# A change to a kernel

A Trainium2 kernel in Tile for eight cores. Each change is traced through the code before it is run; then its result is given, and at the end why.

## The inputs

From the reference program:

~~~python
kernel_name = 'mk_prb_d1_jaxref_r8_3b02d2'
~~~

The reference program's inputs, by name, type and shape, before any split over the cores:

~~~text
L0_attn_hidden_states: bfloat16 [2, 512, 512]
L0_attn_in_proj_w: bfloat16 [18560, 512]
L0_attn_conv_w: bfloat16 [10240, 1, 4]
L0_attn_conv_b: bfloat16 [10240]
L0_attn_dt_bias: bfloat16 [128]
L0_attn_A_log: bfloat16 [128]
L0_attn_D: bfloat16 [128]
L0_attn_norm_weight: bfloat16 [8192]
L0_attn_out_proj_w: bfloat16 [512, 8192]
L0_ffn_W: bfloat16 [512, 512]
L0_ffn_b: bfloat16 [512]
L0_ffn_A: bfloat16 [8, 512, 16]
L0_ffn_B: bfloat16 [8, 16, 512]
L0_ffn_p_scores: bfloat16 [8]
~~~

## The kernel

This version passes the check below.

~~~python
import ml_dtypes
import numpy as np
import concourse.bass as bass
from concourse import mybir
ALLC = ("core_a", "core_b", "hbm")
F32 = mybir.dt.float32
BF = mybir.dt.bfloat16
F16 = mybir.dt.float16
AL = mybir.AluOpType
AF = mybir.ActivationFunctionType
AX = mybir.AxisListType
def input_shard_spec():
    return {
        "L0_attn_dt_bias": (ALLC,),
        "L0_attn_A_log": (ALLC,),
        "L0_attn_D": (ALLC,),
        "L0_attn_norm_weight": (ALLC,),
        "L0_attn_out_proj_w": (None, ALLC),
    }
def _consts():
    P = 128
    i = np.arange(P)
    ident = np.eye(P, dtype=np.float32)
    tri = (i[:, None] <= i[None, :]).astype(np.float32)
    low = (i[:, None] > i[None, :]).astype(np.float32)
    tau = (i % 32) // 4
    hh = i % 4
    live = tau < 4
    m01 = -((tau % 2 == 1) & live).astype(np.float32)
    m2 = 0 * m01
    mA = (tau < 2).astype(np.float32)
    mB = ((tau >= 2) & live).astype(np.float32)
    dA = np.stack([mA * (hh == h) for h in range(4)], 1)
    dB = np.stack([mB * (hh == h) for h in range(4)], 1)
    emask = (i[:, None] // 16 == np.arange(8)[None, :]).astype(np.float32)
    cols = np.concatenate([m01[:, None], m2[:, None], mA[:, None], mB[:, None], dA, dB], 1)
    sel = np.zeros((P, 4, 64), np.float32)
    for p in range(P):
        for c in range(4):
            sel[p, c, 16 * c + p % 16] = 1.0
    f = np.concatenate([ident, tri, low, np.ones((P, P)), cols, np.full((P, 2), -0.5), np.full((P, 2), 0.5), emask, np.full((P, 4), -0.5)], 1).astype(np.float32)
    b = np.concatenate([ident, sel.reshape(P, 256), -32768.0 * low], 1).astype(ml_dtypes.bfloat16)
    return f, b
def kernel(tc, ins, outs):
    nc = tc.nc
    GR = [list(range(8))]
    hid = ins["L0_attn_hidden_states"]
    win = ins["L0_attn_in_proj_w"]
    cw = ins["L0_attn_conv_w"]
    cbias = ins["L0_attn_conv_b"]
    wout = ins["L0_attn_out_proj_w"]
    out = outs[0]
    xf = hid.rearrange("b t d -> (b t) d")
    outf = out.rearrange("b (c R a) o -> b c R a o", c=4, R=8)
    pid = nc.partition_id()
    from contextlib import ExitStack
    with ExitStack() as st:
        cst = st.enter_context(tc.sbuf_pool(name="cst", bufs=1))
        mid = st.enter_context(tc.sbuf_pool(name="mid", bufs=1))
        ps = st.enter_context(tc.psum_pool(name="ps", bufs=1))
        def mm(dtype=F32, n=512):
            return ps.tile([128, n], dtype, name="mm", tag="mm", bufs=2)
        flip = [0]
        def ep(dtype=F32, n=512):
            flip[0] = (flip[0] + 1) % 3
            return (mm, cp, cp)[flip[0]](dtype, n)
        def cp(dtype=F32, n=512):
            return ps.tile([128, n], dtype, name="cp", tag="cp", bufs=4)
        st.enter_context(tc.manual_schedule(engines={mybir.EngineType.Pool, mybir.EngineType.Activation, mybir.EngineType.DVE, mybir.EngineType.SP}))
        early = tc.sbuf_pool(name="early", bufs=1)
        wk = early.__enter__()
        cf, cb = _consts()
        cbt = cst.tile([128, cb.shape[1]], BF, name="cbt")
        nc.sync.dma_start(cbt[:], nc.inline_tensor(cb, name="cb_tab")[:])
        xa = wk.tile([128, 8, 512], BF, name="xa")
        for c in range(4):
            nc.scalar.dma_start(xa[:, 2 * c:2 * c + 2], xf[c * 256:(c + 1) * 256, :].rearrange("(c p) d -> p c d", p=128))
        prow = wk.tile([16, 512], BF, name="prow")
        prb = wk.tile([32, 128], BF, name="prb")
        wbc = cst.tile([128, 4, 256], BF, name="wbc")
        nc.sync.dma_start_transpose(wbc[:, :, 0:128], win[bass.ds(pid * 128 + 16384, 128), :])
        nc.sync.dma_start_transpose(wbc[:, :, 128:256], win[bass.ds(pid * 128 + 17408, 128), :])
        wdt = cst.tile([128, 4, 16], BF, name="wdt")
        nc.sync.dma_start_transpose(wdt[:], win[bass.ds(pid * 16 + 18432, 16), :])
        nc.scalar.dma_start(prow[0:8, :], cw[bass.ds(pid * 1024, 1024)].rearrange("(t p) o k -> t (p o k)", p=128))
        nc.scalar.dma_start(prow[8:9, :], cw[bass.ds(pid * 128 + 8192, 128)].rearrange("(t p) o k -> t (p o k)", p=128))
        nc.scalar.dma_start(prow[9:10, :], cw[bass.ds(pid * 128 + 9216, 128)].rearrange("(t p) o k -> t (p o k)", p=128))
        nc.scalar.dma_start(prb[0:8, :], cbias[bass.ds(pid * 1024, 1024)].rearrange("(t p) -> t p", p=128))
        nc.scalar.dma_start(prb[8:9, :], cbias[bass.ds(pid * 128 + 8192, 128)].unsqueeze(0))
        nc.scalar.dma_start(prb[9:10, :], cbias[bass.ds(pid * 128 + 9216, 128)].unsqueeze(0))
        nc.scalar.dma_start(prb[10:18, :], ins["L0_attn_norm_weight"][:].rearrange("(t p) -> t p", p=128))
        cft = cst.tile([128, cf.shape[1]], F32, name="cft")
        nc.gpsimd.dma_start(cft[:], nc.inline_tensor(cf, name="cf_tab")[:])
        dtb = cst.tile([128, 16], BF, name="dtb")
        nc.gpsimd.dma_start(dtb[:], ins["L0_attn_dt_bias"][:].unsqueeze(0).to_broadcast([128, 16]))
        alb = cst.tile([128, 16], BF, name="alb")
        nc.gpsimd.dma_start(alb[:], ins["L0_attn_A_log"][:].unsqueeze(0).to_broadcast([128, 16]))
        dsk = cst.tile([128, 16], BF, name="dsk")
        nc.gpsimd.dma_start(dsk[:], ins["L0_attn_D"][:].unsqueeze(0).to_broadcast([128, 16]))
        whs = cst.tile([128, 4, 1024], BF, name="whs")
        wgt = cst.tile([128, 4, 1024], BF, name="wgt")
        for q in range(2):
            nc.sync.dma_start_transpose(wgt[:, :, 512 * q:512 * q + 512], win[bass.ds(pid * 1024 + 512 * q, 512), :])
        for q in range(2):
            nc.sync.dma_start_transpose(whs[:, :, 512 * q:512 * q + 512], win[bass.ds(pid * 1024 + (8192 + 512 * q), 512), :])
        wo = cst.tile([128, 8, 512], BF, name="wo")
        nc.sync.dma_start_transpose(wo[:], wout[:, :])
        identf, trif, lowf, onesf = (cft[:, k * 128:(k + 1) * 128] for k in range(4))
        col = lambda k: cft[:, 512 + k:513 + k]
        emask = cft[:, 528:536]
        neghalf = cft[:, 536:540]
        identb = cbt[:, 0:128]
        sel = cbt[:, 128:384].rearrange("p (c m) -> p c m", c=4)
        hpad = mid.tile([128, 16, 516], BF, name="hpad")
        nc.vector.memset(hpad[:, :, 0:3], 0.0)
        aexp = cst.tile([128, 16], F32, name="aexp")
        nc.scalar.activation(aexp[:], alb[:], AF.Exp)
        maskr = cbt[:, 384:512].unsqueeze(1).to_broadcast([128, 4, 128])
        xT = cst.tile([128, 4, 1024], BF, name="xT")
        def lnstats(srcs):
            n = len(srcs)
            mv = wk.tile([128, 4, 2], F32, name="mv", bufs=2)
            for j, src in enumerate(srcs):
                s6 = wk.tile([128, 6], F32, name="s6", bufs=2)
                nc.vector.bn_stats(s6[:], src)
                nc.vector.bn_aggr(mv[:, j], s6[:])
            rs = wk.tile([128, 4], F32, name="rs", bufs=2)
            nc.vector.tensor_single_scalar(rs[:, 0:n], mv[:, 0:n, 1], 1e-5, op=AL.add)
            nc.gpsimd.tensor_tensor(rs[:, 0:n], rs[:, 0:n], neghalf[:, 0:n], AL.pow)
            return mv, rs
        def lnorm(srcs, stats, dsts, evac):
            mv, rs = stats
            res = []
            for j, src in enumerate(srcs):
                xn = wk.tile([128, 512], BF, name="xn", bufs=2)
                nc.vector.tensor_scalar(out=xn[:], in0=src, scalar1=mv[:, j, 0:1], scalar2=rs[:, j:j + 1], op0=AL.subtract, op1=AL.mult)
                pt = ep(BF, 512)
                for k in range(4):
                    nc.tensor.transpose(pt[:, k * 128:(k + 1) * 128], xn[:, k * 128:(k + 1) * 128], identb)
                evac(dsts[j], pt[:].rearrange("p (k t) -> p k t", k=4))
                res.append(xn)
            return res
        def lnapply(g):
            lnorm([xa[:, c] for c in (2 * g, 2 * g + 1)], lnst[g], [xT[:, :, c * 128:(c + 1) * 128] for c in (2 * g, 2 * g + 1)], nc.scalar.copy)
        lnst = {}
        lnst[0] = lnstats([xa[:, c] for c in (0, 1)])
        lnst[1] = lnstats([xa[:, c] for c in (2, 3)])
        lnapply(0)
        lnst[2] = lnstats([xa[:, c] for c in (4, 5)])
        lnapply(1)
        lnst[3] = lnstats([xa[:, c] for c in (6, 7)])
        pcol = cp()
        for k in range(4):
            nc.tensor.matmul(pcol[:, 10 * k:10 * k + 10], prow[0:10, :].rearrange("t (p k) -> t p k", k=4)[:, :, k], identb[0:10, 0:10], start=True, stop=True)
        nc.tensor.matmul(pcol[:, 40:58], prb[0:18, :], identb[0:18, 0:18], start=True, stop=True)
        pcf = cst.tile([128, 58], F32, name="pcf")
        nc.vector.tensor_copy(pcf[:], pcol[:, 0:58])
        cbf = lambda t: pcf[:, 40 + t:41 + t]
        nwf = lambda t: pcf[:, 50 + t:51 + t]
        dg = cst.tile([128, 10, 4, 128], BF, name="dg")
        for t in (8, 9):
            for k in range(4):
                nc.vector.tensor_scalar(out=dg[:, t, k], in0=identb, scalar1=pcf[:, 10 * k + t:10 * k + t + 1], scalar2=None, op0=AL.mult)
        dcol = cst.tile([128, 8], F32, name="dcol")
        for s in range(2):
            nc.gpsimd.tensor_copy(dcol[64 * s:64 * s + 64], dsk[64 * s:64 * s + 64].rearrange("p (t s) -> p t s", s=2)[:, :, s])
        lnapply(2)
        lnapply(3)
        for t in range(8):
            nc.gpsimd.tensor_tensor(dg[:, t], identb.unsqueeze(1).to_broadcast([128, 4, 128]),
                                    pcf[:, 0:40].rearrange("p (k t) -> p t k", k=4)[:, t].unsqueeze(2).to_broadcast([128, 4, 128]), AL.mult)
        dgd = cst.tile([128, 8, 128], BF, name="dgd")
        nc.gpsimd.tensor_tensor(dgd[:], identb.unsqueeze(1).to_broadcast([128, 8, 128]), dcol[:].unsqueeze(2).to_broadcast([128, 8, 128]), AL.mult)
        fx = cst.tile([128, 512], F32, name="fx")
        wf = xa[:, 0:4]
        nc.sync.dma_start_transpose(wf, ins["L0_ffn_W"][:, :])
        xo = xa[:, 6]
        for b in range(2):
            for c in range(4):
                nc.sync.dma_start(xo[64 * b + 16 * c:64 * b + 16 * c + 16],
                                  xf[bass.ds(pid * 16 + (b * 512 + c * 128), 16), :])
        fb = xa[:, 4]
        nc.sync.dma_start(fb, ins["L0_ffn_b"][:].unsqueeze(0).to_broadcast([128, 512]))
        fat = wk.tile([128, 2, 512], BF, name="fat")
        fA = fat[:, 0].rearrange("p (e k r) -> p e k r", e=8, k=4)
        nc.sync.dma_start(fat[:, 0].rearrange("p (e f) -> p e f", e=8), ins["L0_ffn_A"].rearrange("e (p k) r -> p e (k r)", k=4))
        fA2 = fat[:, 1].rearrange("p (k f) -> p k f", k=4)
        fB = xa[:, 5]
        nc.sync.dma_start(fB, ins["L0_ffn_B"].rearrange("e r o -> (e r) o"))
        fp = wk.tile([128, 8], BF, name="fp")
        nc.sync.dma_start(fp[:], ins["L0_ffn_p_scores"][:].unsqueeze(0).to_broadcast([128, 8]))
        def ffn_compute():
            nc.gpsimd.tensor_copy(fA2.rearrange("p k (e r) -> p e k r", e=8), fA)
            xoT = wk.tile([128, 4, 128], BF, name="xoT")
            xoT4 = wk.tile([128, 4, 128], BF, name="xoT4")
            (xn,) = lnorm([xo], lnstats([xo]), [xoT[:]], nc.vector.tensor_copy)
            pt = mm(BF, 512)
            for k in range(4):
                nc.tensor.transpose(pt[:, k * 128:(k + 1) * 128], xn[:].rearrange("p (q k) -> p k q", k=4)[:, k], identb)
            nc.vector.tensor_copy(xoT4[:], pt[:].rearrange("p (k t) -> p k t", k=4))
            pu = mm()
            for k in range(4):
                nc.tensor.matmul(pu[:, 0:128], fA2[:, k], xoT4[:, k], start=(k == 0), stop=(k == 3))
            fpf = wk.tile([128, 1], F32, name="fpf")
            fps = wk.tile([128, 8], F32, name="fps")
            nc.vector.tensor_tensor_reduce(fps[:], fp[:], emask, 1.0, 0.0, AL.mult, AL.add, fpf[:])
            uT = wk.tile([128, 128], BF, name="uT")
            nc.vector.tensor_scalar(out=uT[:], in0=pu[:, 0:128], scalar1=fpf[:], scalar2=None, op0=AL.mult)
            pz = mm()
            for k in range(4):
                nc.tensor.matmul(pz[:], xoT[:, k], wf[:, k], start=(k == 0), stop=(k == 3))
            z = xa[:, 7]
            nc.vector.tensor_tensor(z, pz[:], fb, AL.add)
            pm = mm()
            nc.tensor.matmul(pm[:], uT[:], fB, start=True, stop=True)
            msb = wk.tile([128, 512], BF, name="msb")
            nc.vector.tensor_copy(msb[:], pm[:])
            nrm = wk.tile([128, 4], F32, name="nrm")
            nc.vector.tensor_tensor_reduce(fx[:], z, z, 1.0, 0.0, AL.mult, AL.add, nrm[:, 0:1])
            nc.vector.tensor_tensor_reduce(fx[:], msb[:], msb[:], 1.0, 0.0, AL.mult, AL.add, nrm[:, 1:2])
            nc.gpsimd.tensor_tensor(nrm[:, 0:2], nrm[:, 0:2], cft[:, 526:528], AL.pow)
            nc.vector.tensor_single_scalar(nrm[:, 1:2], nrm[:, 1:2], 1e-6, op=AL.add)
            nc.vector.reciprocal(nrm[:, 2:3], nrm[:, 1:2])
            nc.vector.tensor_scalar(out=nrm[:, 0:1], in0=nrm[:, 0:1], scalar1=0.5, scalar2=nrm[:, 2:3], op0=AL.mult, op1=AL.mult)
            nc.vector.tensor_single_scalar(nrm[:, 3:4], nrm[:, 0:1], 1.0, op=AL.min)
            nc.vector.scalar_tensor_tensor(out=fx[:], in0=msb[:], scalar=nrm[:, 3:4], in1=z, op0=AL.mult, op1=AL.add)
            nc.vector.tensor_tensor(fx[:], fx[:], xo, AL.add)
        dt = cst.tile([128, 8, 16], F32, name="dt")
        sdo = cst.tile([128, 8, 16], F32, name="sdo")
        dcy = cst.tile([128, 8, 16], F32, name="dcy")
        cdec = cst.tile([128, 8, 16], F32, name="cdec")
        Ls = {}
        def decay_ar(b):
            ar = wk.tile([128, 16, 8, 4], F32, name="ar", bufs=2)
            nc.gpsimd.memset(ar[:, :, 4:8], 0.0)
            av4 = av[:, 4 * b:4 * b + 4].rearrange("p c (i h) -> p (c i) h", h=4).unsqueeze(2).to_broadcast([128, 16, 2, 4])
            nc.vector.tensor_copy(ar[:, :, 0:2], av4)
            nc.vector.tensor_scalar(out=ar[:, :, 2:4], in0=av4, scalar1=-1.0, scalar2=None, op0=AL.mult)
            arc = ar[:].rearrange("p (c i) t h -> p c (i t h)", c=4)
            return arc
        def decay_rows(b, arc):
            pv = cp()
            for c in range(4):
                nc.tensor.matmul(pv[:, c * 128:(c + 1) * 128], arc[:, c], trif, start=True, stop=True)
            t0 = wk.tile([128, 512], F16, name="t0")
            nc.vector.tensor_copy(t0[:], pv[:])
            wv = wk.tile([128, 512], F16, name="wv")
            nc.vector.scalar_tensor_tensor(out=wv[:], in0=t0[:], scalar=col(0), in1=pv[:], op0=AL.mult, op1=AL.add)
            rh = cst.tile([128, 4, 4, 128], F16, name=f"rh{b}")
            for h in range(4):
                nc.vector.tensor_scalar(out=rh[:, :, h], in0=wv[:].rearrange("p (c l) -> p c l", c=4),
                                        scalar1=col(4 + h), scalar2=col(8 + h), op0=AL.mult, op1=AL.add)
            lh = cst.tile([128, 4, 128], F16, name=f"lh{b}")
            nc.vector.tensor_scalar(out=lh[:], in0=wv[:].rearrange("p (c l) -> p c l", c=4),
                                    scalar1=col(3), scalar2=col(2), op0=AL.mult, op1=AL.add)
            return lh, rh
        def decay_exps():
            pa = cp()
            avf = av[:].rearrange("p c h -> p (c h)")
            for n, mat in enumerate((trif, lowf, onesf)):
                nc.tensor.matmul(pa[:, 128 * n:128 * n + 128], mat, avf, start=True, stop=True)
            for n, dst in enumerate((sdo, dcy, cdec)):
                nc.scalar.activation(dst[:].rearrange("p c h -> p (c h)"), pa[:, 128 * n:128 * n + 128], AF.Exp)
        def decay_matrix(b, c):
            lh, rh = lr[b]
            L = mid.tile([128, 16, 128], BF, name="L", bufs=5)
            Ls[b, c] = L
            ng = L[:].bitcast(F16)
            masked = b == 0 or c == 0
            for i in range(4):
                pg = ps.tile([128, 4, 128], F32, name="Y", tag="Y", bufs=2)
                pgf = pg[:].rearrange("p h l -> p (h l)")
                if masked:
                    nc.tensor.matmul(pg[:], identb, maskr, start=True, stop=False)
                nc.tensor.matmul(pgf, lh[32 * i:32 * i + 32, c], rh[32 * i:32 * i + 32, c].rearrange("p h l -> p (h l)"),
                                 start=not masked, stop=True)
                if masked:
                    nc.scalar.activation(L[:, 4 * i:4 * i + 4], pg[:], AF.Exp)
                else:
                    nc.scalar.activation(ng[:, 4 * i:4 * i + 4], pg[:], AF.Relu, scale=-1.0)
            if not masked:
                nc.scalar.activation(L[:], ng, AF.Exp, scale=-1.0)
        def inproj(w, wcol, b, pool=mm):
            pp = pool()
            for k in range(4):
                nc.tensor.matmul(pp[:], w[:, k, wcol:wcol + 128], xT[:, k, 512 * b:512 * b + 512], start=(k == 0), stop=(k == 3))
            return pp
        def conv(hp, t, pool=mm):
            pc = pool()
            for k in range(4):
                nc.tensor.matmul(pc[:], dg[:, t, k], hp[:, k:k + 512], start=(k == 0), stop=(k == 3))
            return pc
        bcgall = [mid.tile([128, 8, 10, 128], BF, name=f"bcgall{b}", tag="big", bufs=2) for b in range(2)]
        def bc_in(b):
            pps = [inproj(wbc, 128 * t, b, ep) for t in range(2)]
            for t in range(2):
                nc.vector.tensor_copy(hpad[:, 14 - 2 * b + t, 3:515], pps[t][:])
        def bc_conv(b):
            return [conv(hpad[:, 14 - 2 * b + t], 8 + t, ep) for t in range(2)]
        def bc_gram(b, pcs):
            bt = wk.tile([128, 2, 512], BF, name="bt")
            bcg = wk.tile([128, 10, 128], BF, name="bcg")
            for t in range(2):
                nc.scalar.activation(bt[:, t], pcs[t][:], AF.Silu, bias=cbf(8 + t))
            pt = ep(BF, 512)
            for c in range(3):
                nc.tensor.transpose(pt[:, c * 128:(c + 1) * 128], bt[:, 0, c * 128:(c + 1) * 128], identb)
            nc.vector.tensor_copy(bcg[:, 0:3], pt[:, 0:384].rearrange("p (c n) -> p c n", c=3))
            pg = ep()
            for c in range(4):
                nc.tensor.matmul(pg[:, c * 128:(c + 1) * 128], bt[:, 0, c * 128:(c + 1) * 128], bt[:, 1, c * 128:(c + 1) * 128], start=True, stop=True)
            nc.vector.tensor_tensor(bcg[:, 3:7], pg[:].rearrange("p (c n) -> p c n", c=4), trif.unsqueeze(1).to_broadcast([128, 4, 128]), AL.mult)
            nc.vector.tensor_copy(bcg[:, 7:10], bt[:, 1, 128:512].rearrange("p (c n) -> p c n", c=3))
            return bcg
        hst = cst.tile([128, 8, 1024], BF, name="hst")
        gate = cst.tile([128, 8, 1024], BF, name="gate")
        def hs_in(b, t):
            pp = inproj(whs, 128 * t, b, ep if b == 0 else mm)
            (nc.vector.tensor_copy if b == 0 else nc.scalar.copy)(hpad[:, 8 * b + t, 3:515], pp[:])
        def hs_conv(b, t):
            pc = conv(hpad[:, 8 * b + t], t, ep if b == 0 else mm)
            nc.scalar.activation(hst[:, t, 512 * b:512 * b + 512], pc[:], AF.Silu, bias=cbf(t))
        def gate_in(b, t):
            pp = inproj(wgt, 128 * t, b, ep if b == 0 else mm)
            nc.scalar.activation(gate[:, t, 512 * b:512 * b + 512], pp[:], AF.Silu)
        lr = {}
        bcgf = lambda g: g.rearrange("p a n -> p (a n)")
        with tc.collective(replica_groups=GR, shared_outs=[g[:] for g in bcgall], sems=2) as cc:
            bc_in(0)
            bc_in(1)
            pdt = cp()
            for c in range(8):
                for k in range(4):
                    nc.tensor.matmul(pdt[:, 16 * c:16 * c + 16], xT[:, k, 128 * c:128 * c + 128], wdt[:, k], start=(k == 0), stop=(k == 3))
            dtx = wk.tile([128, 8, 16], F32, name="dtx")
            nc.vector.tensor_tensor(dtx[:], pdt[:, 0:128].rearrange("p (c h) -> p c h", c=8), dtb[:].unsqueeze(1).to_broadcast([128, 8, 16]), AL.add)
            dab = wk.tile([128, 8, 16], F32, name="dab")
            nc.vector.scalar_tensor_tensor(out=dab[:], in0=dtx[:], scalar=-1.0, in1=dtx[:], op0=AL.mult, op1=AL.max)
            nc.scalar.activation(dab[:], dab[:], AF.Exp, scale=-1.0)
            dln = wk.tile([128, 8, 16], F32, name="dln")
            nc.scalar.activation(dln[:], dab[:], AF.Ln, bias=1.0)
            nc.vector.scalar_tensor_tensor(out=dt[:], in0=dtx[:], scalar=0.0, in1=dln[:], op0=AL.max, op1=AL.add)
            av = wk.tile([128, 8, 16], F32, name="av")
            nc.vector.tensor_tensor(av[:], dt[:], aexp[:].unsqueeze(1).to_broadcast([128, 8, 16]), AL.mult)
            nc.vector.tensor_scalar(out=av[:], in0=av[:], scalar1=-1.0, scalar2=-110.0, op0=AL.mult, op1=AL.max)
            pcs = [bc_conv(0), bc_conv(1)]
            rows = decay_ar(0)
            bcg = bc_gram(0, pcs[0])
            inc0 = cc.remote_dma_broadcast_einops(bcgall[0][:].rearrange("p g a n -> p g (a n)"), bcgf(bcg[:]),
                                                  remote_sem=cc.sems[0], repeat="R p f -> S p R f")
            lr[0] = decay_rows(0, rows)
            bcg = bc_gram(1, pcs[1])
            inc1 = cc.remote_dma_broadcast_einops(bcgall[1][:].rearrange("p g a n -> p g (a n)"), bcgf(bcg[:]),
                                                  remote_sem=cc.sems[1], repeat="R p f -> S p R f")
            lr[1] = decay_rows(1, decay_ar(1))
            cc.wait_inc(cc.sems[0], inc0, acquire=[bcgall[0][:]])
            cc.wait_inc(cc.sems[1], inc1, acquire=[bcgall[1][:]])
        nc.gpsimd.tensor_tensor(wo[:], wo[:], pcf[:, 50:58].unsqueeze(2).to_broadcast([128, 8, 512]), AL.mult)
        for t in range(4):
            gate_in(0, t)
        for t in range(4):
            hs_in(0, t)
        decay_exps()
        for c in range(4):
            decay_matrix(0, c)
            hs_in(0, 4 + c)
        decay_matrix(1, 0)
        for t in range(4, 8):
            gate_in(0, t)
        for t in range(8):
            hs_conv(0, t)
        ffn_compute()
        early.__exit__(None, None, None)
        wk2 = st.enter_context(tc.sbuf_pool(name="late", bufs=1, reuse_waits="tile"))
        own = wk2.tile([128, 512], BF, name="own")
        hd = lambda ap: ap.rearrange("p (j g) -> p g j", j=2)
        parts = [wk2.tile([128, 4, 512], BF, name=f"part{b}") for b in range(2)]
        St = {}
        Xd = {}
        Po = {}
        Xw = {}
        Sd = {}
        Yo = {}
        Xg = {}
        def lp(b, dtype=F32, n=512):
            return cp(dtype, n) if b == 0 else ep(dtype, n)
        def prep(b, c):
            G = bcgall[b]
            bc = 4 * b + c
            tok = slice(128 * bc, 128 * bc + 128)
            M = Ls[b, c]
            px = lp(b, BF, 1024)
            for t in range(8):
                nc.tensor.transpose(px[:, 128 * t:128 * t + 128], hst[:, t, tok], identb)
            xd = wk2.tile([128, 16, 64], BF, name="xd", bufs=2)
            Xd[b, c] = xd
            if b == 0:
                nc.vector.tensor_tensor(xd[:], px[:].rearrange("p (h e) -> p h e", e=64),
                                        dt[:, bc].unsqueeze(2).to_broadcast([128, 16, 64]), AL.mult)
            else:
                for h in range(16):
                    nc.scalar.mul(xd[:, h], px[:, 64 * h:64 * h + 64], dt[:, bc, h:h + 1])
            nc.vector.tensor_tensor(M[:].rearrange("p (j g) l -> p j g l", j=2), M[:].rearrange("p (j g) l -> p j g l", j=2),
                                    G[:, :, 3 + c].unsqueeze(1).to_broadcast([128, 2, 8, 128]), AL.mult)
            if c < 3:
                xw = wk2.tile([128, 16, 64], BF, name="xw")
                nc.gpsimd.tensor_tensor(xw[:], xd[:], dcy[:, bc].unsqueeze(2).to_broadcast([128, 16, 64]), AL.mult)
                Xw[b, c] = xw
                if c > 0:
                    sd = wk2.tile([128, 8, 2, 64], BF, name="sd")
                    nc.gpsimd.tensor_tensor(sd[:], St[b, c][:].rearrange("p g (j e) -> p g j e", j=2),
                                            hd(cdec[:, bc]).unsqueeze(3).to_broadcast([128, 8, 2, 64]), AL.mult)
                    Sd[b, c] = sd
        def states(b, c):
            if c == 3:
                return
            G = bcgall[b]
            xw = Xw[b, c]
            Sn = wk2.tile([128, 8, 128], BF, name="S", bufs=2)
            for q in range(2):
                pst = lp(b)
                for g in range(4):
                    nc.tensor.matmul(pst[:, 128 * g:128 * g + 128], G[:, 4 * q + g, c],
                                     xw[:].rearrange("p (j g) e -> p g j e", j=2)[:, 4 * q + g], start=True, stop=True)
                dstS = Sn[:, 4 * q:4 * q + 4].rearrange("p g e -> p (g e)")
                if c > 0:
                    nc.vector.tensor_tensor(dstS, pst[:], Sd[b, c][:, 4 * q:4 * q + 4].rearrange("p g j e -> p (g j e)"), AL.add)
                else:
                    nc.scalar.copy(dstS, pst[:])
            St[b, c + 1] = Sn
        def yoff(b, c):
            if c == 0:
                return
            G = bcgall[b]
            bc = 4 * b + c
            S = St[b, c]
            yo = wk2.tile([128, 1024], BF, name="yo")
            Yo[b, c] = yo
            for q in range(2):
                py = lp(b)
                for g in range(4):
                    nc.tensor.matmul(py[:, 128 * g:128 * g + 128], G[:, 4 * q + g, 6 + c], S[:, 4 * q + g], start=True, stop=True)
                nc.vector.tensor_tensor(
                    yo[:].rearrange("p (j g e) -> p g j e", j=2, g=8)[:, 4 * q:4 * q + 4],
                    py[:].rearrange("p (g j e) -> p g j e", g=4, j=2),
                    hd(sdo[:, bc])[:, 4 * q:4 * q + 4].unsqueeze(3).to_broadcast([128, 4, 2, 64]), AL.mult)
        def ystage(b, c):
            bc = 4 * b + c
            tok = slice(128 * bc, 128 * bc + 128)
            M, xd, yo = Ls[b, c], Xd[b, c], Yo.get((b, c))
            Ys = [ps.tile([128, 4, 128], F32, name="Y", tag="Y", bufs=2) for _ in range(2)]
            for i in range(8):
                nc.tensor.matmul(Ys[i // 4][:, i % 4], dgd[:, i], hst[:, i, tok], start=(i % 4 == 0), stop=False)
            for i in range(8):
                for s in range(2):
                    h = 2 * i + s
                    nc.tensor.matmul(Ys[i // 4][64 * s:64 * s + 64, i % 4], xd[:, h], M[:, h], start=False, stop=(c == 0 and i % 4 == 3))
            if c > 0:
                for i in range(8):
                    nc.tensor.matmul(Ys[i // 4][:, i % 4], yo[:, 128 * i:128 * i + 128], identb, start=False, stop=(i % 4 == 3))
            xg = wk2.tile([128, 8, 128], BF, name="xg", bufs=2)
            Xg[b, c] = xg
            for q in range(2):
                nc.vector.tensor_tensor(xg[:, 4 * q:4 * q + 4], Ys[q][:], gate[:, 4 * q:4 * q + 4, tok], AL.mult)
        def outp(b, c):
            xg = Xg[b, c]
            pgm = lp(b)
            for i in range(8):
                nc.tensor.matmul(pgm[:, 0:128], xg[:, i], xg[:, i], start=(i == 0), stop=(i == 7))
            po = lp(b)
            for i in range(8):
                nc.tensor.matmul(po[:], xg[:, i], wo[:, i], start=(i == 0), stop=(i == 7))
            Po[b, c] = pgm, po
        def evac(b, c):
            pgm, po = Po[b, c]
            gscr = wk2.tile([128, 128], F32, name="gscr")
            rr = wk2.tile([128, 2], F32, name="rr", bufs=2)
            nc.vector.tensor_tensor_reduce(gscr[:], pgm[:, 0:128], identf, 1.0, 0.0, AL.mult, AL.add, rr[:, 0:1])
            nc.vector.tensor_scalar(out=rr[:, 1:2], in0=rr[:, 0:1], scalar1=1.0 / 1024.0, scalar2=1e-5, op0=AL.mult, op1=AL.add)
            nc.gpsimd.tensor_tensor(rr[:, 1:2], rr[:, 1:2], col(12), AL.pow)
            nc.scalar.mul(parts[b][:, c], po[:], rr[:, 1:2])
        def scatter(cc, b):
            recvp = recvps[b]
            inc = cc.remote_dma_broadcast_einops(recvp[:].rearrange("p c o -> p (c o)"), parts[b][:].rearrange("p c o -> p (c o)"),
                                                 remote_sem=cc.sems[2 * b], rearrange="R (S a) f -> S (R a) f")
            cc.wait_inc(cc.sems[2 * b], inc, acquire=[recvp[:]])
        def reduce(b):
            pr = cp()
            for c in range(4):
                nc.tensor.matmul(pr[64 * b:64 * b + 64, :], sel[:, c], recvps[b][:, c], start=(c == 0), stop=(c == 3))
            nc.vector.tensor_tensor(own[64 * b:64 * b + 64], pr[64 * b:64 * b + 64], fx[64 * b:64 * b + 64], AL.add)
        def gather(cc, b):
            ev = every[64 * b:64 * b + 64]
            inc = cc.remote_dma_broadcast_einops(ev, own[64 * b:64 * b + 64], remote_sem=cc.sems[2 * b + 1], repeat="R p f -> S p R f")
            cc.wait_inc(cc.sems[2 * b + 1], inc, acquire=[ev])
        def store(b):
            for c in range(4):
                (nc.sync if c % 2 == 0 or b == 0 else nc.scalar).dma_start(
                    outf[b, c].rearrange("R a o -> a R o"), every[64 * b + 16 * c:64 * b + 16 * c + 16])
        recvps = [wk2.tile([128, 4, 512], BF, name=f"recvp{b}") for b in range(2)]
        def fill_a(c):
            for t in range(3 * c, min(3 * c + 3, 8)):
                hs_in(1, t)
            for t in range(3 * c, min(3 * c + 3, 8)):
                hs_conv(1, t)
        def fill_b(c):
            for t in range(3 * c, min(3 * c + 3, 8)):
                gate_in(1, t)
            if c < 3:
                decay_matrix(1, c + 1)
        prep(0, 0)
        states(0, 0)
        for c in range(4):
            yoff(0, c)
            if c > 0:
                evac(0, c - 1)
            if c < 3:
                prep(0, c + 1)
            else:
                prep(1, 0)
            ystage(0, c)
            states(*((0, c + 1) if c < 3 else (1, 0)))
            fill_a(c)
            outp(0, c)
            fill_b(c)
        ev = mid.tile([128, 8, 1280], BF, name="every", tag="big", bufs=2)
        every = ev[:, :, 0:512]
        with tc.collective(replica_groups=GR, shared_outs=[recvps[0][:], recvps[1][:], every], sems=4) as cc:
            evac(0, 3)
            scatter(cc, 0)
            for c in range(4):
                yoff(1, c)
                if c > 0:
                    evac(1, c - 1)
                if c < 3:
                    prep(1, c + 1)
                if c == 2:
                    reduce(0)
                    gather(cc, 0)
                ystage(1, c)
                if c < 3:
                    states(1, c + 1)
                outp(1, c)
            evac(1, 3)
            scatter(cc, 1)
            reduce(1)
            gather(cc, 1)
        store(0)
        store(1)
~~~

## The check

Each version is built for the chip and then run in the instruction-level simulator with its race detector on. The run must end, and the outputs must be finite and agree with the reference within bounds. A version can fail by a data race, a semaphore race, a deadlock, NaN or inf, wrong values, a read of memory that it has not written, or a refusal by the build. The simulator fills memory that was never written with NaN and refuses most reads of bytes that still belong to an earlier tile. Tile gives a tile its slot at its first write; tiles of one tag take their slots in the order in which the code first writes them, while other ready work may be reordered; a deadlock over slots is found when the kernel is built.

## Change 1, to the kernel above

~~~diff
--- before.py
+++ after.py
@@ -116,6 +116,11 @@
         aexp = cst.tile([128, 16], F32, name="aexp")
         nc.scalar.activation(aexp[:], alb[:], AF.Exp)
         maskr = cbt[:, 384:512].unsqueeze(1).to_broadcast([128, 4, 128])
+        ars = []
+        for b in range(2):
+            ar = wk.tile([128, 16, 8, 4], F32, name=f"ar{b}")
+            nc.gpsimd.memset(ar[:, :, 4:8], 0.0)
+            ars.append(ar)
         xT = cst.tile([128, 4, 1024], BF, name="xT")
         def lnstats(srcs):
             n = len(srcs)
@@ -229,10 +234,10 @@
         sdo = cst.tile([128, 8, 16], F32, name="sdo")
         dcy = cst.tile([128, 8, 16], F32, name="dcy")
         cdec = cst.tile([128, 8, 16], F32, name="cdec")
+        dtw = cst.tile([128, 8, 16], F32, name="dtw")
         Ls = {}
         def decay_ar(b):
-            ar = wk.tile([128, 16, 8, 4], F32, name="ar", bufs=2)
-            nc.gpsimd.memset(ar[:, :, 4:8], 0.0)
+            ar = ars[b]
             av4 = av[:, 4 * b:4 * b + 4].rearrange("p c (i h) -> p (c i) h", h=4).unsqueeze(2).to_broadcast([128, 16, 2, 4])
             nc.vector.tensor_copy(ar[:, :, 0:2], av4)
             nc.vector.tensor_scalar(out=ar[:, :, 2:4], in0=av4, scalar1=-1.0, scalar2=None, op0=AL.mult)
@@ -261,6 +266,7 @@
                 nc.tensor.matmul(pa[:, 128 * n:128 * n + 128], mat, avf, start=True, stop=True)
             for n, dst in enumerate((sdo, dcy, cdec)):
                 nc.scalar.activation(dst[:].rearrange("p c h -> p (c h)"), pa[:, 128 * n:128 * n + 128], AF.Exp)
+            nc.vector.tensor_tensor(dtw[:], dt[:], dcy[:], AL.mult)
         def decay_matrix(b, c):
             lh, rh = lr[b]
             L = mid.tile([128, 16, 128], BF, name="L", bufs=5)
@@ -355,7 +361,6 @@
             lr[1] = decay_rows(1, decay_ar(1))
             cc.wait_inc(cc.sems[0], inc0, acquire=[bcgall[0][:]])
             cc.wait_inc(cc.sems[1], inc1, acquire=[bcgall[1][:]])
-        nc.gpsimd.tensor_tensor(wo[:], wo[:], pcf[:, 50:58].unsqueeze(2).to_broadcast([128, 8, 512]), AL.mult)
         for t in range(4):
             gate_in(0, t)
         for t in range(4):
@@ -367,6 +372,8 @@
         decay_matrix(1, 0)
         for t in range(4, 8):
             gate_in(0, t)
+        for t in range(8):
+            nc.vector.tensor_scalar(out=wo[:, t], in0=wo[:, t], scalar1=nwf(t), scalar2=None, op0=AL.mult)
         for t in range(8):
             hs_conv(0, t)
         ffn_compute()
@@ -394,18 +401,21 @@
                 nc.tensor.transpose(px[:, 128 * t:128 * t + 128], hst[:, t, tok], identb)
             xd = wk2.tile([128, 16, 64], BF, name="xd", bufs=2)
             Xd[b, c] = xd
+            if c < 3:
+                xw = wk2.tile([128, 16, 64], BF, name="xw")
+                Xw[b, c] = xw
             if b == 0:
                 nc.vector.tensor_tensor(xd[:], px[:].rearrange("p (h e) -> p h e", e=64),
                                         dt[:, bc].unsqueeze(2).to_broadcast([128, 16, 64]), AL.mult)
             else:
                 for h in range(16):
                     nc.scalar.mul(xd[:, h], px[:, 64 * h:64 * h + 64], dt[:, bc, h:h + 1])
+            if c < 3:
+                nc.vector.tensor_tensor(xw[:], px[:].rearrange("p (h e) -> p h e", e=64),
+                                        dtw[:, bc].unsqueeze(2).to_broadcast([128, 16, 64]), AL.mult)
             nc.vector.tensor_tensor(M[:].rearrange("p (j g) l -> p j g l", j=2), M[:].rearrange("p (j g) l -> p j g l", j=2),
                                     G[:, :, 3 + c].unsqueeze(1).to_broadcast([128, 2, 8, 128]), AL.mult)
             if c < 3:
-                xw = wk2.tile([128, 16, 64], BF, name="xw")
-                nc.gpsimd.tensor_tensor(xw[:], xd[:], dcy[:, bc].unsqueeze(2).to_broadcast([128, 16, 64]), AL.mult)
-                Xw[b, c] = xw
                 if c > 0:
                     sd = wk2.tile([128, 8, 2, 64], BF, name="sd")
                     nc.gpsimd.tensor_tensor(sd[:], St[b, c][:].rearrange("p g (j e) -> p g j e", j=2),
~~~

### Trace

1. Hunks, in order.
 - `ars`: two named tiles `ar0`, `ar1` in `wk`, each with an early Pool memset of `[:, :, 4:8]`.
 - `dtw`: a new `cst` tile, 8·16·4 = 512 bytes per partition.
 - `decay_ar`: its tile and memset are replaced by `ars[b]`.
 - `decay_exps`: one DVE multiply of `dt` and `dcy` into `dtw`.
 - The Pool scaling of `wo` is removed. Eight DVE `tensor_scalar` calls follow the second `gate_in` loop.
 - `prep`: `xw` (tag `xw`, one slot) is written by DVE from `px` (PSUM) and `dtw`, no longer by Pool from `xd` and `dcy`.

2. `ars`. Would two live tiles share one slot? The pool has bufs=1, but the names differ. `rh0` and `rh1` are named the same way in the bufs=1 pool `cst`, and both are written before `decay_matrix(0, 0)` reads either, so names make separate slots. Old tag: 2 × 2048 bytes; new tags: 2048 + 2048. Growth is zero.

3. Bytes of `ar`. The t axis has 8 entries. Memset writes 4..7; in `decay_ar`, DVE writes 0..1 from `av4` and 2..3 from -`av4`. All 8 are written before the matmul with `arc[:, c]`. For b=0 and b=1 the tiles are distinct, so nothing overwrites the zeros. The memset stands after `wk` is opened and before any use, and Tile adds the Pool-to-PE dependency. The tiles live until `decay_rows`, before `early.__exit__`. Nothing is unwritten.

4. Space, in bytes per partition, since the kernel is full.
 - `cst` before: cbt 1024, wbc 2048, wdt 128, cft 2160, three 32-byte tiles 96, whs+wgt+wo 24576, aexp 64, xT 8192, pcf 232, dg 10240, dcol 32, dgd 2048, fx 2048, dt/sdo/dcy/cdec 2048, rh 8192, lh 2048, hst+gate 32768. Sum 97944.
 - `mid`: hpad 16512, L 20480, big 40960. Sum 77952.
 - `late`: own 1024, parts 8192, xd 4096, xw 2048, sd 2048, S 4096, yo 2048, xg 4096, gscr 512, rr 16, recvp 8192. Sum 36368. `early` sums to about 30 KB, less than `late`.
 - Total before 212264, plus 512 for `dtw` is 212776. Padding to 32 bytes adds 16 (cft), 24 (pcf) and 48 (rr): 212864.
 - The Trainium skill puts usable SBUF at about 208 KiB, 212992 bytes. That leaves 128 bytes. It fits, but any small reservation by the builder beyond the scratch would count; the printed lines show none.

5. `dtw`. Are `dt` and `dcy` complete? `dt` is written inside the first collective by DVE; `dcy` by ACT just above in `decay_exps`. The multiply follows both in the code and takes two fp32 SBUF operands starting at partition 0. Its reader `prep(0, 0)` is later. `dtw[:, bc]` has 16 heads, like `dt[:, bc]`. Written once, under this name, before the first read.

6. `wo`. `nwf(t)` is `pcf[:, 50+t]`. The `prb` rows 10..17 (norm weight) land in columns 40+10..40+17, so t=0 reads column 50, t=4 column 54, t=7 column 57: the columns the removed Pool operation used. In-place bf16 with an fp32 [128,1] scalar is legal, and exact overlap does no harm in the two-port modes. The removed operation's waits were on the `wo` transpose and on `pcf`; both now fall to DVE. First reader: `outp(0, 0)`, later in the code, ordered by Tile. No second scaling is left.

7. `xw` value. Old: bf16(px·dt)·dcy. New: px·(dt·dcy) with one fewer bf16 rounding. `dcy` is an exp of a sum of non-positive terms, so finite and at most 1. Layout `(h e)` matches `xd`. DVE takes one PSUM input (`px`, bf16, one 2048-byte bank) and one SBUF input, the form already used for `xd` when b=0. The values stay within rounding of the old ones.

8. For b=1, `px` is read by ACT (16 `scalar.mul`) and then by DVE. Could these reads collide in one bank? ACT↔DVE reads in one bank × quadrant do raise an error, as the Trainium skill's PSUM page states. Both go through the same Tile tile, and Tile serializes any same-bank pair of two engines within a tensor. DVE waits for the muls, and release of `px` waits for both readers. No unordered pair remains.

9. Could the one `xw` slot deadlock now that the in-order DVE waits for it?
 - `prep(0, 0)`: the slot is free.
 - `prep(0, 1)` at c=0: needs the matmuls of `states(0, 0)`, earlier in the code. Their `pst` tiles are evacuated by `nc.scalar.copy`, also earlier.
 - `prep(0, 2)` at c=1: needs `states(0, 1)`, whose DVE adds with `sd` stand earlier in DVE order.
 - `prep(0, 3)`: no `xw`.
 - `prep(1, 0)` at c=3: needs `states(0, 2)`, issued in trip c=1.
 - `prep(1, 2)` at c=1 of the second loop: needs `states(1, 1)`, issued in trip c=0.
 Every wait points backwards.

10. PSUM slots. `px` is held until `xw` is written. At c=1 with b=0, the cp tiles are pgm and po of `outp(0, 0)` and two py; `evac(0, 0)` stands before `prep(0, 2)` and frees pgm and po, so `px` gets a slot without needing a later DVE instruction. The calls to `ep` are unchanged in number and order, so `flip` rotates as before. No cycle appears.

11. Other neighbours. `sd` on Pool now follows no `xw`; it reads `St[b, c]`, written by earlier ACT or DVE, with its own dependency. `xd` keeps two slots and is now read only by `ystage`. No semaphore of either collective is touched, and the removed Pool operation came after both `cc.wait_inc` lines.

12. Weighing. No step found a fault. The riskiest new access is the DVE read of `px` beside the ACT reads for b=1, closed by Tile's same-bank serialization on `px`. The remaining doubt is the 128-byte SBUF margin, which would show as a build refusal. The forecast is that the version should pass.

Verdict before the run: it passes the check (chance of passing: 82 in 100).

### Result

The version was refused by the build.

~~~text
ValueError: Not enough space for pool "late" with 35.5625 kb per partition, max_allocated=0 in MemoryType.SB. There was 35.53125 kb per partition left
Pool allocated at kernel.py:438
~~~

## Trying a fix

The message asks 35.5625 kb for pool "late", 36416 bytes, and finds 35.53125 kb, 36384: it is 32 bytes short. Step 4's sum for "late", 36368 plus 48 of padding for `rr`, is that 36416; what is too high is its 128 bytes of spare room. Change 1 leaves "late" and "mid" as large as before and adds one thing, `dtw` in `cst`, 512 bytes. Without it 36896 bytes were left, 480 to spare. A repair must free at least 32 bytes. After the change `dcy` has no reader except the multiply into `dtw`, since `prep` reads `dtw` instead. The product can therefore be written back into `dcy`, which needs no second tile, keeps fp32 and keeps the DVE form of `xw`. Shrinking a working tile would cost precision or buffering instead.

~~~diff
--- before.py
+++ after.py
@@ -235,5 +235,4 @@
         dcy = cst.tile([128, 8, 16], F32, name="dcy")
         cdec = cst.tile([128, 8, 16], F32, name="cdec")
-        dtw = cst.tile([128, 8, 16], F32, name="dtw")
         Ls = {}
         def decay_ar(b):
@@ -267,5 +266,5 @@
             for n, dst in enumerate((sdo, dcy, cdec)):
                 nc.scalar.activation(dst[:].rearrange("p c h -> p (c h)"), pa[:, 128 * n:128 * n + 128], AF.Exp)
-            nc.vector.tensor_tensor(dtw[:], dt[:], dcy[:], AL.mult)
+            nc.vector.tensor_tensor(dcy[:], dt[:], dcy[:], AL.mult)
         def decay_matrix(b, c):
             lh, rh = lr[b]
@@ -413,5 +412,5 @@
             if c < 3:
                 nc.vector.tensor_tensor(xw[:], px[:].rearrange("p (h e) -> p h e", e=64),
-                                        dtw[:, bc].unsqueeze(2).to_broadcast([128, 16, 64]), AL.mult)
+                                        dcy[:, bc].unsqueeze(2).to_broadcast([128, 16, 64]), AL.mult)
             nc.vector.tensor_tensor(M[:].rearrange("p (j g) l -> p j g l", j=2), M[:].rearrange("p (j g) l -> p j g l", j=2),
                                     G[:, :, 3 + c].unsqueeze(1).to_broadcast([128, 2, 8, 128]), AL.mult)
~~~

The room left for "late" rises by 512 bytes to 36896 against 36416 needed. The multiply into `dcy` overlaps its input exactly, element by element, and follows the ACT write of `dcy`; `prep` reads it only later, so no reader sees the plain decay. The risk is a fault that the refusal hid: a slot wait of `xw` or `px` in DVE order. The waits recounted point backwards in the code, so a pass is likely. Chance of passing: 90 in 100.

The patched version passed the check.

The run confirms that the version builds and passes once the 512 bytes of `dtw` are gone; it was not run on a chip. The patch cures the fault for the check and gives up only the plain decay in `dcy` after `decay_exps`. "Shrinking a working tile would cost precision or buffering" is false: `prep` reads no `dtw` slice for c = 3, so six of the eight would do, 128 bytes less, with the index adapted.

## Why change 1 failed

The rule comes from the message: a pool must fit in what the pools still open leave. `cst` stays open while `late` is opened, and before the change 480 bytes were to spare there, which protected the kernel. The `ars` tiles cost nothing: they lie in `early`, closed before `late`, and replace a two-slot tag of equal size.

If the limit is 208 KiB, 160 bytes are held by no printed tile, likely a small reservation of the builder (not confirmed).

On a chip. The build refuses this version, so no program exists and nothing reaches a chip.

The trace in hindsight. Step 4 went wrong in its close. It wrote "That leaves 128 bytes. It fits", though the Trainium skill gives the usable size only as about 208 KiB. The step took an approximate limit as exact and assumed that nothing but printed tiles occupies SBUF, while noting that a small reservation would count. The build had 160 bytes less than the step counted.

What the printed code did show: by that count the passing kernel had 640 bytes free, and `dtw` took 512 of them in a pool that does not close before `late`. The 128 bytes left, under a tenth of a percent of a limit known only approximately, should have set the forecast toward a refusal or near even, rather than 82 for a pass. The fact that decides against `dtw` also stood in the diff: the removed Pool multiply was the last reader of `dcy`, so the product needed no tile of its own. The patched version keeps the rest of the change and passes, so the order of slots and waits in steps 9 and 10 holds in the check.

To carry over. When a change adds a tile to a pool that stays open in a nearly full kernel, add all open pools in padded bytes where they are largest together, here at the entry of the last pool. Treat a remainder of a hundred or so bytes under an approximate limit as undecided, not as a fit.
